# A change to a kernel

A Trainium2 kernel in raw Bass. Each change is traced through the code before it is run; then its result is given, and at the end why.

## The kernel

This version passes the check below. Parts that the changes do not touch are left out, as marked.

~~~python
import math
from contextlib import ExitStack
import concourse.bass as bass
from concourse import mybir
def audio_tower(nc, t, out):
    f32 = mybir.dt.float32
    f32r = mybir.dt.float32r
    ALU = mybir.AluOpType
    ACT = mybir.ActivationFunctionType
    AX = mybir.AxisListType.X
    B, L, D = out.shape
    CB = 4
    NCH = B // CB
    NP = NCH // 2
    CT = CB * L
    TOK = B * L
    G = L + 1
    NS = 16
    NE = 6
# ... lines 20 to 24 left out
    K = 7
    HEADS = 16
    OH = K * HEADS
    NPART = 11
    LG0 = 400
# ... lines 30 to 33 left out
    SCALE = float(D // HEADS) ** -0.5
    EPS = 1e-5
    HB = 2
    NH = NCH // HB
# ... lines 38 to 45 left out
    with ctx:
        def sb(name, shape, dt=f32):
            return ctx.enter_context(nc.sbuf_tensor("s_" + name, shape, dt))
        def sem(name):
            return ctx.enter_context(nc.semaphore(name))
        xfm = sb("xfm", [128, TOK])
        xnfm = sb("xnfm", [128, TOK])
        H = sb("H", [L, B, D])
        cols = sb("cols", [128, NCOL])
        rows = sb("rows", [128, 4, D])
        ident = sb("ident", [128, 128])
        wprep = sb("wprep", [128, 6, 128])
        w_D = sb("w_D", [128, 128])
        w_mem = sb("w_mem", [128, 128])
        MR = sb("MR", [64, 128])
        keyb = sb("keyb", [64, 1])
        unused = sb("unused", [128, 2])
        mem_b = sb("mem_b", [128, 1])
        stat = sb("stat", [L, 2, CB, 6])
        mv = sb("mv", [L, 2, CB, 2])
        rs2 = sb("rs2", [L, 2, 2, CB])
        rstd, rstd2 = rs2[:, :, 0], rs2[:, :, 1]
        pa2 = sb("pa2", [L, 2, 2, CB])
        pa = pa2[:, :, 0]
        mhalf2 = sb("mhalf2", [L, 2, CB])
        mhalf = mhalf2[:, 0]
        inv2 = sb("inv2", [L, CB])
        xs = sb("xs", [L, 2, CB, D])
        smallw = sb("smallw", [128, 32])
        A_pos = sb("A_pos", [128, NS])
        A_inj = sb("A_inj", [128, NS])
        A_half = sb("A_half", [128, NS])
# ... lines 78 to 84 stand in the diff
        XD = D + 4
# ... lines 86 to 92 stand in the diff
            taken[0] = 0
        def take(*shape, parts=128):
            n = 1
            for s in shape:
                n *= s
            view = R[0:parts, taken[0]:taken[0] + n]
            taken[0] += n
            assert taken[0] <= R_COLS
            if len(shape) > 1:
                ax = "abcd"[:len(shape)]
                view = view.rearrange("p (" + " ".join(ax) + ") -> p " + " ".join(ax),
                                      **{x: s for x, s in zip(ax, shape)})
            return view
        def bank(b, parts=128, n=CT):
            return psum[0:parts, b, 0:n]
        def bank_tm(b):
            return psum[0:L, b, 0:CB * D].rearrange("p (j d) -> p j d", j=CB)
        wload = sem("wload")
        stage_done = sem("stage_done")
# ... lines 112 to 118 left out
        def wait_apart(eng, s, value):
            eng.wait_ge(s, value)
            if not isinstance(value, int):
                eng.sem_inc(apart, 1)
        class Tally:
            def __init__(self, eng, s):
                self.eng, self.sem, self.base, self.n = eng, s, 0, 0
            def add(self, ins):
                self.n += 1
                return ins.then_inc(self.sem, 1)
            def wait(self, apart=False):
                (wait_apart(self.eng, self.sem, self.base + self.n) if apart
                 else self.eng.wait_ge(self.sem, self.base + self.n))
            def loop(self, trips, per):
                start = self.base + self.n
                with self.eng.Fori(0, trips) as i:
                    self.base, self.n = start + i * per, 0
                    yield i
                    assert self.n == per, (self.n, per)
# ... lines 138 to 144 stand in the diff
            return tile[:, bass.ds(c * CB, CB), :]
        def col(name, k=0):
            return cols[:, at[name] + k:at[name] + k + 1]
        class Norm:
            def __init__(self, tag, n):
                self.n = n
                self.var_ready = sem(tag + "_var_ready")
                self.rstd_ready = sem(tag + "_rstd_ready")
# ... lines 153 to 155 left out
                self.xT_free = sem(tag + "_xT_free")
        def norm_stats(dve, nm, step, src, u, two=False):
            for j in range(CB):
                step.add(dve.bn_stats(stat[:, u, j, :], src[:, j, :]))
            step.wait(True)
            for j in range(CB):
                ins = dve.bn_aggr(mv[:, u, j, :], stat[:, u, j, :])
            if two:
                step.add(ins)
                step.wait(True)
                var = mv[:, u, :, 1]
                step.add(dve.tensor_scalar(pa2[:, u, 0, :], var, EPS, None, ALU.add))
                step.add(dve.tensor_scalar(pa2[:, u, 1, :], var, 1.0 + EPS, EPS * EPS, ALU.mult, ALU.add))
                step.wait()
                step.add(dve.reciprocal(inv2[:, :], pa2[:, u, 0, :]))
                step.wait()
                ins = dve.tensor_tensor(pa2[:, u, 1, :], pa2[:, u, 1, :], inv2[:, :], ALU.mult)
            ins.then_inc(nm.var_ready, 1)
# ... lines 174 to 182 left out
        def norm_apply(dve, nm, u, c, two=False):
            dve.wait_ge(nm.xT_ready, nm.n * (c + 1))
            if two:
                dve.wait_ge(nm.xs1_ready, c + 1)
            for j in range(CB):
                ins = dve.tensor_scalar(xs[:, u, j, :], H[:, bass.ds(c * CB + j, 1), :].rearrange("p a d -> p (a d)"),
                                        mv[:, u, j, 0:1], rstd[:, u, j:j + 1], ALU.subtract, ALU.mult)
            ins.then_inc(nm.xs_ready, 1)
        def norm_second(act, nm, u, c, keep=None):
            wait_apart(act, nm.xs_ready, c + 1)
            if keep is None:
                wait_apart(act, nm.xT_ready, nm.n * (c + 1))
            for j in range(CB):
                dst = xs1[:, u, j, :]
                if keep is not None:
                    dst = keep[:, bass.ds(c * CB + j, 1), :].rearrange("p a d -> p (a d)")
                ins = act.activation(dst, xs[:, u, j, :], ACT.Identity, scale=rstd2[:, u, j:j + 1], bias=0.0)
            ins.then_inc(nm.xs1_ready, 1)
        def norm_transposes(pe, nm, u, c, banks):
            for w in range(nm.n):
                if w:
                    pe.wait_ge(nm.xs1_ready, c + 3)
                else:
                    pe.wait_ge(nm.xs_ready, c + 1)
                pe.wait_ge(nm.xT_free, nm.n * c + w + 1)
                b = banks[w if nm.n == 2 else u]
                for j in range(CB):
                    ins = pe.transpose(psum[:, b, j * L:(j + 1) * L], (xs1 if w else xs)[:, u, j, :], ident[0:L, 0:L])
                ins.then_inc(nm.xT_ready, 1)
        def norm_copies(act, nm, u, c, banks, scale=None, bias=None, dst=xfm, hi=None):
            for w in range(nm.n):
                wait_apart(act, nm.xT_ready, 2 * nm.n + nm.n * c + w + 1)
                b = banks[w if nm.n == 2 else u]
                if w == 0:
                    if nm.n == 1 and hi is not None:
                        act.activation(fm(hi, u), bank(b), ACT.Copy)
                    ins = act.activation(dst[:, u] if dst is lgx else fm(dst, c), bank(b), ACT.Copy)
                else:
                    act.activation(fm(hi, c), bank(b), ACT.Identity, scale=scale, bias=bias)
                    ins = act.activation(fm(xnfm, c), bank(b), ACT.Identity, scale=scale, bias=bias)
                ins.then_inc(nm.xT_free, 1)
# ... lines 224 to 229 left out
        fill_done = sem("fill_done")
# ... lines 231 to 246 left out
        bufB = take(2, TOK)
        bufC = take(2, TOK)
# ... lines 249 to 255 left out
        split_lo = sb("split_lo", [128, NE * FF], f32r)
        w_hi, w_lo = (x[:, 0:8 * D].rearrange("p (s u k d) -> p s u k d", s=2, u=2, k=2) for x in (split_hi, split_lo))
        v1_hi, v1_lo = (x[:, :].rearrange("p (e f) -> p e f", e=NE) for x in (split_hi, split_lo))
        xn_hi = sb("xn_hi", [128, TOK], f32r)
        xn_lo = sb("xn_lo", [128, TOK], f32r)
        w_hi_ready, w_split, x_split = sem("w_hi_ready"), sem("w_split"), sem("x_split")
        part = sb("part", [128, 2, NH])
        mean = sb("mean", [128, 2])
        skip_b = sb("skip_b", [128, 1])
# ... lines 265 to 267 left out
        bc_free = sem("bc_free")
        Y_zero, Y_added = sem("Y_zero"), sem("Y_added")
        th_ready, ea_ready, ra_ready = sem("th_ready"), sem("ea_ready"), sem("ra_ready")
        th_free, ea_free, ra_free = sem("th_free"), sem("ea_free"), sem("ra_free")
# ... lines 272 to 277 stand in the diff
        cF = take(2, CT)
        lgx = take(2, CT)
        lg = take(B, NE, parts=L)
        nC = Norm("c", 1)
        hm_mm = sem("hm_mm")
        sig_ready = sem("sig_ready")
        hm_free = sem("hm_free")
        cF_ready = sem("cF_ready")
        cT_ready = sem("cT_ready")
        cT_free = sem("cT_free")
        lg_mm, lg_free = sem("lg_mm"), sem("lg_free")
        BP = 2 * CB
        ex = take(B, NE, parts=L)
        cand = take(B, NE, parts=L)
        r1 = take(B, parts=L)
        r2 = take(B, parts=L)
# ... lines 294 to 302 left out
        before = take(L, parts=L)
# ... lines 304 to 306 left out
        token = take(B, XD - D, parts=L)
# ... lines 308 to 320 left out
        ids = take(NTILE).bitcast(mybir.dt.uint32)
        tile_e = sb("tile_e", [1, NTILE], mybir.dt.int32)
        rt_const, token_ready, ones_ready = sem("rt_const"), sem("token_ready"), sem("ones_ready")
        cnt_mm, cum_ready, cnt_read = sem("cnt_mm"), sem("cum_ready"), sem("cnt_read")
# ... lines 325 to 331 stand in the diff
        w12_ready = sem("w12_ready")
        scat_done = sem("scat_done")
        xt_ready = [sem("xt_ready0"), sem("xt_ready1")]
        xT_mm = sem("xT_mm")
# ... lines 336 to 426 left out
        def _(sp):
# ... lines 428 to 430 left out
            sp.dma_start(ident[:, :], t["ident"]).then_inc(ident_ready, 16)
# ... lines 432 to 434 left out
            sp.dma_start(wprep[:, 0:3, :], t["w_full"]).then_inc(wload, 16)
            sp.dma_start(wprep[0:64, 3, :], t["key_WT"]).then_inc(wload, 16)
            sp.dma_start(wprep[0:64, 4, 0:64], t["M_T"]).then_inc(wload, 16)
            sp.dma_start(wprep[0:64, 5, :], t["recall_W"]).then_inc(wload, 16)
            sp.dma_start(keyb[:, :], t["key_b"]).then_inc(wload, 16)
            sp.dma_start(smallw[:, 0:NE + NPART], t["smallw"]).then_inc(wload, 16)
            sp.dma_start(prio[:, :], t["prio"]).then_inc(wload, 16)
            sp.dma_start(wBC[:, :, :, :], t["wBC"][0]).then_inc(wBC_ready, 16)
            with sp.Fori(1, NP) as i:
                for u in range(2):
                    sp.wait_ge(y_mm, i * 2 + u + 1)
                    sp.dma_start(xg[:, u], t["xg"][bass.ds(i * 2 + u, 1)].rearrange("a p j n -> (a p) j n"))\
                        .then_inc(xg_ready[u], 16)
            def load_pair(i):
                sp.wait_ge(w_split, i)
# ... lines 450 to 464 stand in the diff
                              (rpb_w, "rpb_w"), (posc, "posc")):
                sp.dma_start(dst, t[name]).then_inc(wE_ready, 16)
            for dst, name in ((v1, "v1"), (v2, "v2"), (v2b, "v2b"), (b1b, "b1b"), (b2T, "b2T"), (pwT, "pwT"),
                              (diag, "diag"), (ones4, "ones4")):
                sp.dma_start(dst, t[name]).then_inc(wF_ready, 16)
            sp.wait_ge(tile_ready, 2)
            x_at = [sp.alloc_register("x_at0"), sp.alloc_register("x_at1")]
            sp.wait_ge(scat_done, 16 * B)
            with sp.Fori(0, NTILE // 2) as i:
                for u in range(2):
                    sp.reg_load(x_at[u], tile_x[0:1, bass.ds(i * 2 + u, 1)])
                    sp.wait_ge(id_ready, i * 2 + u + 1)
                    sp.dma_start(xt[:, u], x_sorted[bass.ds(sp.snap(x_at[u], min_val=0, max_val=XROWS - TS), TS)])\
# ... lines 478 to 490 left out
            for u in range(2):
                sp.wait_ge(out_done[u], 16 * (NP + 1))
        @block.gpsimd
        def _(pool):
# ... lines 495 to 512 left out
            def split_x(c):
                pool.wait_ge(nA.xT_free, 2 + 2 * c + 2)
# ... lines 515 to 525 left out
            pool.memset(Y[:, :], 0.0).then_inc(Y_zero, 1)
            pool.wait_ge(Y_zero, 1)
            def add_state(n, u, first=False):
                wait_apart(pool, prod_ready, n + 3)
                if not first:
                    wait_apart(pool, Y_added, 16 * n)
                pool.dma_start(Y[:, :], bufC[:, u], accum_op=ALU.add, max_dma_last_dim=TOK // 2 * 4)\
                    .then_inc(Y_added, 16)
            def mean_of(n, u):
                wait_apart(pool, bc_free, NH + (n * 2 + 1) * NH)
# ... lines 536 to 546 left out
            for i in step.loop(NPAIR - 2, 2 * 2):
                for u in range(2):
                    mean_of(i * 2 + 2 + u, u)
                for u in range(2):
# ... lines 551 to 557 stand in the diff
            def scatter(i, lo, hi):
                for b in range(i * BP + lo, i * BP + hi):
# ... lines 560 to 579 stand in the diff
            for n in range(NTILE):
                pool.wait_ge(id_ready, 2 + n + 1)
                pool.wait_ge(ot_ready, n + 3)
                pool.indirect_dma_start(y_rows, bass.IndirectOffsetOnAxis(ap=ids[:, n:n + 1], axis=0),
# ... lines 584 to 586 left out
            stage_end(pool, 4)
# ... lines 588 to 642 left out
        def _(act):
# ... lines 644 to 647 left out
            act.activation(A_pos[:, :], cols[:, at["A_log"]:at["A_log"] + NS], ACT.Exp).then_inc(prep_act, 1)
            act.sem_inc(y_fm_ready, 2)
            act.sem_inc(nA.xT_free, 2)
            def load_table(func, k):
                act.activation(unused[:, k:k + 1], ident[:, 0:1], func)
# ... lines 653 to 658 left out
            def embed_norm(c):
# ... lines 660 to 663 left out
                for j in range(CB):
                    ins = act.activation(yn[:, u, j, :], bank_tm(2 + u)[:, j, :], ACT.Identity,
                                         scale=rstd0[:, u, j:j + 1], bias=nmr0[:, u, j:j + 1])
                ins.then_inc(yT_free, 1)
            def softplus(c):
# ... lines 669 to 672 left out
                act.activation(d, d, ACT.Ln, bias=1.0, scale=1.0).then_inc(delta_act, 1)
# ... lines 674 to 684 left out
            act.sem_inc(nA.xs1_ready, 2)
# ... lines 686 to 706 left out
            act.sem_inc(bc_free, NH)
# ... lines 708 to 718 left out
            def exp_plus(n, u):
                wait_apart(act, ra_free, n + 1)
# ... lines 721 to 731 left out
            def silus(i, us=(0, 1), first=False):
                for u in us:
                    n = i * 2 + u
                    act.wait_ge(prod_ready, n + 1)
                    for h in range(NH):
                        wait_apart(act, bc_mm, n * 2 * NH + h + 1)
                        act.activation(group(bufB, u, h), psum[:, h * HB:(h + 1) * HB, 0:CT], ACT.Silu,
                                       bias=cols[:, bass.ds(n + at["B_b"], 1)], scale=1.0,
                                       accum_out=part[:, u, h:h + 1]).then_inc(bc_free, 1)
                    if not first:
                        act.wait_ge(Y_added, 16 * n - 16)
                    for h in range(NH):
                        wait_apart(act, bc_mm, n * 2 * NH + NH + h + 1)
                        act.activation(group(bufC, u, h), psum[:, h * HB:(h + 1) * HB, 0:CT], ACT.Silu,
                                       bias=cols[:, bass.ds(n + at["C_b"], 1)], scale=1.0).then_inc(bc_free, 1)
            act.wait_ge(delta_act, 2 * NCH)
            tanh(0, 0)
            first_plus(NP, NCH).then_inc(ra_ready, 1)
# ... lines 750 to 755 left out
            with act.Fori(0, NPAIR // 2 - 1) as i:
                for s in range(2):
                    decays(i * 2 + s + 1)
                    weights_hi(i * 2 + s + 2, s)
# ... lines 760 to 787 stand in the diff
            stage_end(act, 3)
            act.sem_inc(hid_ready, 2)
            act.sem_inc(ot_ready, 2)
            def gelu(t, u):
                act.wait_ge(hT_mm, t + 1)
                act.wait_ge(h_mm, t + 3)
                act.activation(hid[:, u], psum[:, 2 + u, 0:HID], ACT.Gelu).then_inc(hid_ready, 1)
            def rows_out(t, u, stored=None):
# ... lines 796 to 798 left out
                act.activation(ot[:, u], psum[:, 6 + u, 0:D], ACT.Copy).then_inc(ot_ready, 1)
# ... lines 800 to 811 left out
            act.sem_inc(nE.xT_free, 2)
            act.mul(qb, col("qkv_b"), SCALE).then_inc(qb_ready, 1)
            act.wait_ge(qb_ready, 1)
            norm_copies(act, nE, 1, 0, (7, 7))
            act.sem_inc(nF.xT_free, 2)
            act.sem_inc(f_free, 2)
            def gelus(f, lo, hi):
                if not 0 <= f < NCH:
                    return
                for layer, e, j in FFN[lo:hi]:
                    if layer == 1:
# ... lines 823 to 826 left out
                        act.activation(fh[0:kk, e % 3, j], bank(j % 2 if e % 2 == 0 else (j + 1) % 2, kk), ACT.Gelu,
                                       bias=col("b1", 2 * e + j) if j < 2 else b1b[:, e:e + 1], scale=1.0)\
                            .then_inc(f_free, 1)
            def qkv_out(c):
                for k, b in enumerate((6, 7, 3)):
                    act.wait_ge(qkv_mm, c * 3 + k + 1)
                    act.activation(qkv[:, c % 2, k], bank(b), ACT.Identity,
                                   bias=qb if k == 0 else col("qkv_b", k),
                                   scale=SCALE if k == 0 else 1.0).then_inc(qkv_ready, 1)
            def scores_out(c):
                act.wait_ge(S_mm, 4 * (c + 1))
                act.activation(S_fm, bank(3, OH), ACT.Copy).then_inc(S_ready, 1)
# ... lines 839 to 843 left out
            def shares_out(c):
                act.wait_ge(PT_ready, c + 1)
                act.activation(P_hi[:, c % 2], bank(3, OH), ACT.Copy).then_inc(P_hi_ready, 1)
# ... lines 847 to 868 left out
        def _(dve):
# ... lines 870 to 885 left out
            dve.tensor_scalar(A_c[:, :], A_c[:, :], 0.5, None, ALU.mult).then_inc(A_ready, 1)
# ... lines 887 to 920 left out
            def stream_norm(c):
                dve.wait_ge(nA.rstd_ready, c + 1)
# ... lines 923 to 932 left out
            def memory_weight():
                dve.wait_ge(prep_mm, 1)
                dve.tensor_copy(MR[:, :], psum[0:64, 7, 0:D]).then_inc(prep_cp, 1)
            def memory_bias():
                dve.wait_ge(prep_mm, 2)
                step.add(dve.tensor_copy(w_mem[:, :], psum[:, 7, 0:D]))
                dve.tensor_tensor(mem_b[:, :], psum[:, 7, D:D + 1], col("recall_b"), ALU.add).then_inc(prep_read, 1)
# ... lines 940 to 968 left out
            dve.sem_inc(th_free, 2)
            dve.sem_inc(ea_free, 1)
            dve.sem_inc(ra_free, 2)
            dve.sem_inc(prod_ready, 2)
# ... lines 973 to 981 left out
            def drive(n, u):
                dve.wait_ge(ea_free, n + 2)
                dve.wait_ge(mean_ready, n + 1)
                dve.scalar_tensor_tensor(bufB[:, u], bufB[:, u], mean[:, u:u + 1], th[:, u],
                                         ALU.subtract, ALU.mult).then_inc(th_free, 1)
            def recur(n, u):
                step.wait()
                dve.wait_ge(th_free, 2 + n + 1)
                dve.tensor_tensor_scan(bufB[:, u], ra[:, u], bufB[:, u], 0.0, ALU.mult, ALU.add).then_inc(ra_free, 1)
            def read_out(n, u):
                dve.wait_ge(ra_free, 2 + n + 1)
# ... lines 993 to 998 stand in the diff
                recur(n, 0)
                if weights:
                    weights_lo(i + 1, s)
                read_out(n, 0)
                drive(n + 1, 1)
                recur(n + 1, 1)
# ... lines 1005 to 1011 stand in the diff
            injection(0, 0)
            decay(0, 0)
            drive(0, 0)
            recur(0, 0)
            read_out(0, 0)
# ... lines 1017 to 1023 left out
            read_out(1, 1)
            injection(3, 1)
            decay(3, 1)
            for i in step.loop(NPAIR // 2 - 1, 2 * 2 * 2):
# ... lines 1028 to 1063 stand in the diff
                return x.rearrange("p (e o) -> p e o", o=1).to_broadcast([L, NE, BP])
            def tt(o, a, b, op):
                step.add(dve.tensor_tensor(o, a, b, op))
                step.wait()
            order = prio[0:L, 0:NE].rearrange("p (o e) -> p o e", o=1)
            def choose(i):
                at8 = bass.ds(i * BP, BP)
                lg8, c8, m1, m3 = lg[:, at8, :], cand[:, at8, :], r1[:, at8], r3[:, at8]
                oh8, cum8 = (x[:, bass.ds(i, 1)].rearrange("p a e k -> p (a e) k") for x in (ohE, cum))
                dve.wait_ge(lg_mm, i * 2 + 4)
                step.add(dve.tensor_copy(lg8.rearrange("p (u j) e -> p u (j e)", u=2),
                                         psum[0:L, 6:8, LG0:LG0 + CB * NE]))
                step.wait()
                dve.sem_inc(lg_free, 2)
                step.add(dve.tensor_reduce(m1, lg8, AX, ALU.max))
                step.wait()
                tt(c8, lg8, by_seq(m1), ALU.is_equal)
                tt(c8, c8, order.to_broadcast([L, BP, NE]), ALU.mult)
                step.add(dve.tensor_reduce(m3, c8, AX, ALU.max))
                step.wait()
                tt(oh8.rearrange("p e k -> p k e"), c8, by_seq(m3), ALU.is_equal)
                dve.tensor_tensor_scan(cum8.rearrange("p e k -> p (e k)"), rest.rearrange("p e k -> p (e k)"),
                                       oh8.rearrange("p e k -> p (e k)"), 0.0, ALU.mult, ALU.add).then_inc(cum_ready, 1)
                step.add(dve.tensor_tensor(ohS, oh8, by_expert(sign), ALU.mult))
            def place(i):
                cum8 = cum[:, bass.ds(i, 1)].rearrange("p a e k -> p (a e) k")
                dve.wait_ge(cum_ready, i + 1)
                dve.wait_ge(cnt_mm, i + 1)
                dve.tensor_tensor(rank, cum8, by_expert(psum[0:L, 0, LG0:LG0 + NE]), ALU.add).then_inc(cnt_read, 1)
                dve.wait_ge(cnt_read, i + 1)
                step.wait()
# ... lines 1095 to 1130 stand in the diff
            step.add(dve.tensor_reduce(n_tiles, over, AX, ALU.add))
            step.wait()
            step.add(dve.tensor_tensor_scan(start[:, 1:1 + NE], ones[0:1, 0:NE], n_tiles, 0.0, ALU.mult, ALU.add))
            step.wait()
# ... lines 1135 to 1146 left out
            dve.tensor_tensor(lg, lg, by_seq(r1, B), ALU.subtract).then_inc(rt_a, 1)
# ... lines 1148 to 1165 left out
            dve.sem_inc(id_ready, 2)
            def tile_in(t, u):
                dve.wait_ge(xT_mm, t + 3)
                dve.tensor_copy(ids[:, bass.ds(t, 1)], xt[:, u, D:D + 1]).then_inc(id_ready, 1)
                dve.wait_ge(h_mm, t + 1)
                dve.tensor_scalar(xeT[:, u], psum[:, u, 0:TS], col("ffn_gamma"), None, ALU.mult).then_inc(xeT_ready, 1)
            def hidden_copy(t, u):
                dve.wait_ge(o_mm, t + 1)
                dve.wait_ge(hT_mm, t + 3)
                dve.tensor_copy(hidT[:, u].rearrange("p j t -> p (j t)"), psum[:, 4 + u, 0:HID]).then_inc(hidT_ready, 1)
# ... lines 1176 to 1191 left out
            def normed_e(c):
                dve.wait_ge(nE.rstd_ready, c + 1)
                norm_apply(dve, nE, 1 - c % 2, c)
            def normed_f(c):
                dve.wait_ge(nF.rstd_ready, c + 1)
                norm_apply(dve, nF, c % 2, c)
            dve.sem_inc(fo_free, 2)
            dve.sem_inc(facc_add, 2)
            for u in range(2):
                dve.sem_inc(out_done[u], 16)
# ... lines 1202 to 1238 left out
            def store_chunk(g):
# ... lines 1240 to 1243 left out
                dve.tensor_tensor(fo[:, g % 2], bank_tm(7), seqs(H, g), ALU.add).then_inc(out_ready, 1)
# ... lines 1245 to 1280 left out
            def split_stream(c):
                dve.wait_ge(nF.xT_free, c + 3)
# ... lines 1283 to 1385 left out
        def _(pe):
            pe.sem_inc(y_mm, 2)
            pe.sem_inc(yT_ready, 2)
            pe.sem_inc(nA.xT_ready, 4)
            pe.sem_inc(yT_free, 2)
# ... lines 1391 to 1412 left out
            def delta(c):
                pe.wait_ge(nA.xT_free, 2 + 2 * c + 2)
                pe.wait_ge(delta_read, c + 1)
                pe.matmul(bank(6 + c % 2), wprep[:, 1, :], fm(xnfm, c), start=True, stop=True).then_inc(delta_mm, 1)
            def to_fm(nm, i, banks):
                for u in range(2):
                    norm_transposes(pe, nm, u, i * 2 + u, banks)
            pe.sem_inc(delta_read, 2)
# ... lines 1421 to 1423 left out
            for c in range(NCH + 3):
# ... lines 1425 to 1430 left out
                if c == 2:
                    pe.wait_ge(prep_cp, 1)
                    pe.matmul(psum[:, 7, 0:D], wprep[0:64, 3, :], MR[:, :], start=True, stop=True)
                    pe.matmul(psum[:, 7, D:D + 1], MR[:, :], keyb[:, :], start=True, stop=True).then_inc(prep_mm, 1)
# ... lines 1435 to 1448 left out
            def states(i, s, first=False):
                for u in range(2):
# ... lines 1451 to 1453 left out
                    for k in range(2):
                        for h in range(NH):
                            if first and u == 0 and k == 0 and h == NH - 1:
                                pe.wait_ge(delta_read, 2 + NCH)
                            pe.wait_ge(bc_free, n * 2 * NH + k * NH + h + 1)
                            for c in range(h * HB, (h + 1) * HB):
                                a, b = c * CT, (c + 1) * CT
                                pe.matmul(bank(c), w_hi[:, s, u, k, :], xn_lo[:, a:b], start=True, stop=False)
                                pe.matmul(bank(c), w_lo[:, s, u, k, :], xn_hi[:, a:b], start=False, stop=False)
                                ins = pe.matmul(bank(c), w_hi[:, s, u, k, :], xn_hi[:, a:b], start=False, stop=True)
# ... lines 1464 to 1466 left out
            states(1, 1)
            with pe.Fori(1, NPAIR // 2) as i:
                states(i * 2, 0)
                states(i * 2 + 1, 1)
# ... lines 1471 to 1512 stand in the diff
                    pe.wait_ge(cum_ready, i + 1)
                if i:
                    pe.wait_ge(cnt_read, i)
                pe.matmul(n, ones, first_n, start=True, stop=False)
                for k in range(i):
                    ins = pe.matmul(n, ones, cum[:, k, :, BP - 1], start=False, stop=(total and k == i - 1))
# ... lines 1519 to 1539 stand in the diff
                pe.wait_ge(xt_ready[u], 8 * (t - u) + 16)
                pe.transpose(psum[:, u, 0:TS], xt[:, u, 0:D], ident[:, :]).then_inc(xT_mm, 1)
            e_new = [pe.alloc_register("e_new0"), pe.alloc_register("e_new1")]
            e_old = [pe.alloc_register("e_old0"), pe.alloc_register("e_old1")]
            def next_expert(t, u, keep=True):
                if keep:
                    pe.reg_mov(e_old[u], e_new[u])
                pe.reg_load(e_new[u], tile_e[0:1, bass.ds(t, 1)])
            def expert(reg):
                return pe.snap(reg, min_val=0, max_val=NE - 1)
            def layer1(t, u, e):
                pe.wait_ge(xeT_ready, t + 1)
                pe.wait_ge(hid_ready, t + 1)
                pe.matmul(psum[:, 2 + u, 0:HID], xeT[:, u], w1[:, bass.ds(e, 1), :].rearrange("p a h -> p (a h)"),
# ... lines 1554 to 1567 left out
            for s in (xT_mm, h_mm, hT_mm, o_mm):
                pe.sem_inc(s, 2)
# ... lines 1570 to 1594 left out
            pe.sem_inc(nE.xT_ready, 2)
            norm_transposes(pe, nE, 1, 0, (7, 7))
            pe.wait_ge(wE_ready, 6 * 16)
            pe.sem_inc(nF.xT_ready, 2)
            pe.sem_inc(fo_mm, 3)
            def ffn(f, lo, hi):
                if not 0 <= f < NCH:
                    return
                for layer, e, j in FFN[lo:hi]:
                    kk = D if j < 2 else FR
                    if layer == 1:
# ... lines 1606 to 1612 left out
                        pe.matmul(o, w_hi_, fm(xn_hi, f % 2), start=False, stop=True).then_inc(f_mm, 1)
# ... lines 1614 to 1630 left out
            def qkv_of(c):
                pe.wait_ge(nE.xT_free, c + 3)
                if c:
                    pe.wait_ge(pb_free, c * K)
                for k, b in enumerate((6, 7, 3)):
                    pe.matmul(bank(b), w_qkv[:, k, :], fm(xfm, c), start=True, stop=True).then_inc(qkv_mm, 1)
# ... lines 1637 to 1668 left out
            def spread_out(c, o):
# ... lines 1670 to 1681 left out
                pe.matmul(bank(6 + o % 2), spread_r[:, o, :], P_hi[:, c % 2], start=False, stop=True).then_inc(pb_mm, 1)
# ... lines 1683 to 1733 left out
def kernel(**inp):
# ... lines 1735 to 1738 left out
    B, S, C = a["x"].shape
    L = (S - 16) // 8 + 1
    G, D, CB, NS, NE, K, HEADS = L + 1, 128, 4, 16, 6, 7, 16
# ... lines 1742 to 1760 left out
    t["ident"] = np.eye(128, dtype=f)
# ... lines 1762 to 1766 left out
    t["key_b"] = a["L0_attn_key_b"].reshape(64, 1)
    t["smallw"] = c_(np.concatenate([a["L0_ffn_w_gating"], a["L1_ffn_router_w"].T], axis=1))
    t["prio"] = c_(np.broadcast_to(np.arange(16, 0, -1).astype(f)[None], (128, 16)))
    TOK = B * L
    NTILE = (TOK + NE * 127) // 128
    NTILE += NTILE % 2
    NTHR = -(-TOK // 128)
    RX = TOK + 128
    spare = NTILE - TOK // 128
    XROWS = NE // 2 * RX + spare * 128
# ... lines 1777 to 1782 stand in the diff
    low = np.arange(NE) // 2 * RX
    first_n = np.where(s > 0, low - 1, -(low + RX)).astype(f)
    t["before"] = np.triu(np.ones((L, L), f), 1)
    t["first_n"] = np.zeros((L, NE), f)
    t["first_n"][0] = first_n
    t["sign"] = c_(np.broadcast_to(s.astype(f)[None], (L, NE)))
    t["thr"] = (first_n[:, None] + 128 * np.arange(NTHR)[None]).astype(f)[None]
    t["tile_no"] = np.arange(NTILE).astype(f)[None]
    t["tile_at"] = (np.where(s > 0, low, low + RX - 128)[None] - empty[:, None]
                    + 128 * s[None] * np.arange(NTILE)[:, None]).astype(f)[None]
    t["tile_rest"] = empty.astype(f)[None]
# ... lines 1794 to 1796 left out
    bw = a["L0_attn_B_W"].reshape(D, D, NS).transpose(2, 0, 1)
    cw = a["L0_attn_C_W"].reshape(D, D, NS).transpose(2, 0, 1)
# ... lines 1799 to 1823 left out
    parts = [(6,), (5, 1), (4, 2), (4, 1, 1), (3, 3), (3, 2, 1), (3, 1, 1, 1), (2, 2, 2), (2, 2, 1, 1),
             (2, 1, 1, 1, 1), (1, 1, 1, 1, 1, 1)]
# ... lines 1826 to 1839 left out
~~~

## The check

Each version is built for the chip and then run in the instruction-level simulator with its race detector on. The run must end, and the outputs must be finite and agree with the reference within bounds. A version can fail by a data race, a semaphore race, a deadlock, NaN or inf, wrong values, a read of memory that it has not written, or a refusal by the build. The simulator fills memory that was never written with NaN and refuses most reads of bytes that still belong to an earlier tile.

## Change 1, to the kernel above

~~~diff
--- before.py
+++ after.py
@@ -78,7 +78,8 @@
         A_neg = sb("A_neg", [128, NS])
         A_c = sb("A_c", [128, NS])
         gate = sb("gate", [L, B])
-        slot = sb("slot", [L, B], mybir.dt.uint32)
+        LS = -(-L // 16) * 16
+        slot = sb("slot", [LS, B], mybir.dt.uint32)
         R_COLS = 10 * TOK + 1
         R = sb("R", [128, R_COLS])
         psum = ctx.enter_context(nc.psum_tensor("psum", [128, 8, 512], f32))
@@ -86,7 +87,7 @@
         RX = TOK + TS
         EMPTY = NE // 2 * RX
         XROWS = EMPTY + (NTILE - TOK // TS) * TS
-        x_sorted = nc.dram_tensor("x_sorted", (XROWS, XD), f32, kind="Internal").ap()
+        x_sorted = nc.dram_tensor("x_sorted", (XROWS + (LS - L) * B, XD), f32, kind="Internal").ap()
         y_rows = nc.dram_tensor("y_rows", (TOK + XROWS, D), f32, kind="Internal").ap()
         taken = [0]
         def fresh():
@@ -138,7 +139,7 @@
                 self.base, self.n = start + trips * per, 0
         def stage_end(eng, k):
             eng.drain().then_inc(stage_done, 1)
-            eng.wait_ge(stage_done, 4 * (k - 1))
+            eng.wait_ge(stage_done, 4 * (k - 2))
         def fm(tile, c):
             return tile[:, bass.ds(c * CT, CT)]
         def seqs(tile, c):
@@ -272,6 +273,7 @@
         mean_ready = sem("mean_ready")
         prod_ready = sem("prod_ready")
         skip_mm = sem("skip_mm")
+        last_read, y_summed = sem("last_read"), sem("y_summed")
         fresh()
         Y = xnfm
         sig = take(2, CT)
@@ -325,7 +327,7 @@
         tile_ready, slot_ready, id_ready = sem("tile_ready"), sem("slot_ready"), sem("id_ready")
         w1 = take(NE, HID)
         w2 = take(NE, HT, D)
-        XN = take(B, XD, parts=L)
+        XN = take(B, XD, parts=LS)
         xt = take(2, XD)
         xeT = take(2, TS)
         ot = take(2, D)
@@ -450,15 +452,17 @@
                 sp.dma_start(wBC[:, :, :, :], t["wBC"][bass.ds(i, 1)].rearrange("a p u k d -> (a p) u k d"))\
                     .then_inc(wBC_ready, 16)
             load_pair(1)
-            sp.dma_start(x_sorted.rearrange("(p a) d -> p (a d)", p=128),
+            sp.dma_start(slot[L:LS, :].bitcast(f32), t["unread"]).then_inc(fill_done, 16)
+            sp.dma_start(x_sorted[0:XROWS].rearrange("(p a) d -> p (a d)", p=128),
                          t["x_init"].rearrange("(p a) d -> p (a d)", p=128)).then_inc(fill_done, 16)
             with sp.Fori(2, NPAIR) as i:
                 load_pair(i)
-            sp.wait_ge(stage_done, 4)
+            sp.wait_ge(last_read, NH)
             for dst, name in ((token, "token"), (before, "before"), (first_n, "first_n"),
                               (rest, "rest"), (sign, "sign"), (thr, "thr"), (tile_no, "tile_no"),
                               (tile_at, "tile_at"), (tile_rest, "tile_rest")):
                 sp.dma_start(dst, t[name]).then_inc(rt_const, 16)
+            sp.wait_ge(skip_mm, NH)
             sp.dma_start(w1, t["w1"]).then_inc(w12_ready, 16)
             sp.dma_start(w2, t["w2"]).then_inc(w12_ready, 16)
             for dst, name in ((w_qkv, "w_qkv"), (w_proj, "w_proj"), (sel, "sel"), (spread, "spread"),
@@ -551,7 +555,6 @@
                     add_state(i * 2 + 2 + u, u)
             mean_of(NS - 2, 0)
             mean_of(NS - 1, 1)
-            stage_end(pool, 2)
             def rstd_c(c):
                 pool.wait_ge(nC.var_ready, c + 1)
                 norm_pool(pool, nC, step, c % 2, c, nC.rstd_ready, True)
@@ -560,20 +563,22 @@
                     pool.indirect_dma_start(x_sorted, bass.IndirectOffsetOnAxis(ap=slot[:, b:b + 1], axis=0),
                                             XN[:, b, :], None).then_inc(scat_done, 16)
             pool.wait_ge(rt_const, 9 * 16)
-            pool.tensor_copy(XN[:, :, D:XD], token).then_inc(token_ready, 1)
+            pool.wait_ge(skip_mm, NH)
+            pool.tensor_copy(XN[0:L, :, D:XD], token).then_inc(token_ready, 1)
             pool.wait_ge(token_ready, 1)
-            pool.wait_ge(fill_done, 16)
-            for c in range(4):
-                rstd_c(c)
+            pool.wait_ge(fill_done, 2 * 16)
+            rstd_c(0)
+            rstd_c(1)
+            rstd_c(2)
             for i in range(NP):
                 pool.wait_ge(nC.xs1_ready, 2 + 2 * i + 2)
                 pool.wait_ge(slot_ready, i + 1)
-                if i < NP - 2:
-                    scatter(i, 0, 1)
-                    rstd_c(2 * i + 4)
-                    scatter(i, 1, 2)
-                    rstd_c(2 * i + 5)
+                if i < NP - 1:
+                    scatter(i, 0, 2)
+                    rstd_c(2 * i + 3)
                     scatter(i, 2, BP)
+                    if i < NP - 2:
+                        rstd_c(2 * i + 4)
                 else:
                     scatter(i, 0, BP)
             stage_end(pool, 3)
@@ -760,28 +765,34 @@
                     silus(i * 2 + s + 1)
             decays(NPAIR - 1)
             silus(NPAIR - 1)
-            stage_end(act, 2)
+            load_table(ACT.Sigmoid, 0)
+            for h in range(NH):
+                act.wait_ge(skip_mm, h + 1)
+                act.activation(Y[:, h * HB * CT:(h + 1) * HB * CT].rearrange("p (s n) -> p s n", s=HB),
+                               psum[:, h * HB:(h + 1) * HB, 0:CT], ACT.Identity, bias=skip_b[:, 0:1], scale=1.0)\
+                    .then_inc(y_summed, 1)
             act.sem_inc(nC.xT_free, 2)
-            def gates(i):
-                for u in range(2):
-                    act.wait_ge(hm_mm, i * 2 + u + 1)
-                    act.wait_ge(hm_free, i * 2 + u + 1)
-                    act.activation(sig[:, u], bank(2 + u), ACT.Sigmoid, bias=col("gate_b"), scale=1.0)\
-                        .then_inc(sig_ready, 1)
-            def logits_in(i):
-                for u in range(2):
-                    norm_second(act, nC, u, i * 2 + u, XN[:, :, 0:D])
-                for u in range(2):
-                    act.wait_ge(lg_mm, i * 2 + u + 1)
-                    norm_copies(act, nC, u, i * 2 + u, (6, 7), dst=lgx)
+            def gate_of(c):
+                act.wait_ge(hm_mm, c + 1)
+                act.wait_ge(hm_free, c + 1)
+                act.activation(sig[:, c % 2], bank(2 + c % 2), ACT.Sigmoid, bias=col("gate_b"), scale=1.0)\
+                    .then_inc(sig_ready, 1)
+            def logits_in(c):
+                act.wait_ge(lg_mm, c + 1)
+                norm_copies(act, nC, c % 2, c, (6, 7), dst=lgx)
+            def stream_row(c):
+                norm_second(act, nC, c % 2, c, XN[0:L, :, 0:D])
             act.sem_inc(nC.xs1_ready, 2)
-            gates(0)
-            gates(1)
-            with act.Fori(1, NP - 1) as i:
-                gates(i + 1)
-                logits_in(i - 1)
-            logits_in(NP - 2)
-            logits_in(NP - 1)
+            gate_of(0)
+            gate_of(1)
+            for i in range(NP):
+                for c in (2 * i + 2, 2 * i + 3):
+                    if c < NCH:
+                        gate_of(c)
+                for c in (2 * i, 2 * i + 1):
+                    logits_in(c)
+                for c in (2 * i, 2 * i + 1):
+                    stream_row(c)
             act.wait_ge(rt_a, 1)
             act.activation(ex, lg, ACT.Exp).then_inc(rt_b, 1)
             load_table(ACT.Gelu, 0)
@@ -993,6 +1004,14 @@
                 dve.wait_ge(bc_free, NH + (n * 2 + 2) * NH)
                 dve.scalar_tensor_tensor(bufC[:, u], bufB[:, u], A_c[:, bass.ds(n, 1)], bufC[:, u],
                                          ALU.mult, ALU.mult).then_inc(prod_ready, 1)
+            def last_read_out():
+                n = NS - 1
+                dve.wait_ge(ra_free, 2 + n + 1)
+                dve.wait_ge(bc_free, NH + (n * 2 + 2) * NH)
+                for h in range(NH):
+                    a, b = h * HB * CT, (h + 1) * HB * CT
+                    dve.scalar_tensor_tensor(bufC[:, 1, a:b], bufB[:, 1, a:b], A_c[:, n:n + 1], bufC[:, 1, a:b],
+                                             ALU.mult, ALU.mult).then_inc(last_read, 1)
             def pair(i, s, more=True, weights=True):
                 n = i * 2
                 drive(n, 0)
@@ -1005,7 +1024,9 @@
                 if more:
                     injection(n + 2, 0)
                     decay(n + 2, 0)
-                read_out(n + 1, 1)
+                    read_out(n + 1, 1)
+                else:
+                    last_read_out()
                 if more:
                     injection(n + 3, 1)
                     decay(n + 3, 1)
@@ -1028,36 +1049,31 @@
                 pair(i * 2 + 1, 0)
                 pair(i * 2 + 2, 1)
             pair(NPAIR - 1, 0, False, False)
-            dve.wait_ge(Y_added, 16 * (NS - 2))
-            for h in range(NH):
-                dve.wait_ge(skip_mm, h + 1)
-                y3 = Y[:, h * HB * CT:(h + 1) * HB * CT].rearrange("p (s n) -> p s n", s=HB)
-                dve.scalar_tensor_tensor(y3, psum[:, h * HB:(h + 1) * HB, 0:CT], skip_b[:, 0:1], y3, ALU.add, ALU.add)
-            stage_end(dve, 2)
+            dve.wait_ge(last_read, NH)
             dve.sem_inc(hm_free, 2)
             dve.sem_inc(cT_free, 2)
             dve.sem_inc(lg_free, 2)
-            def memory_read(i):
-                for u in range(2):
-                    c = i * 2 + u
-                    dve.wait_ge(sig_ready, c + 1)
-                    dve.wait_ge(cT_ready, c + 1)
-                    step.add(dve.scalar_tensor_tensor(cF[:, u], bank(u), mem_b[:, 0:1], sig[:, u], ALU.add, ALU.mult))
-                    step.wait()
-                    dve.sem_inc(hm_free, 1)
-                    dve.tensor_tensor(cF[:, u], cF[:, u], fm(Y, c), ALU.add).then_inc(cF_ready, 1)
-            def onto_stream(i):
-                for u in range(2):
-                    c = i * 2 + u
-                    dve.wait_ge(cT_ready, c + 3)
-                    step.add(dve.tensor_tensor(seqs(H, c), bank_tm(4 + u), seqs(H, c), ALU.add))
-                    step.wait()
-                    dve.sem_inc(cT_free, 1)
-                    norm_stats(dve, nC, step, seqs(H, c), u, True)
-            def normed(i):
-                for u in range(2):
-                    dve.wait_ge(nC.rstd_ready, i * 2 + u + 1)
-                    norm_apply(dve, nC, u, i * 2 + u, True)
+            def memory_read(c):
+                if not c < NCH:
+                    return
+                u = c % 2
+                dve.wait_ge(sig_ready, c + 1)
+                dve.wait_ge(cT_ready, c + 1)
+                step.add(dve.scalar_tensor_tensor(cF[:, u], bank(u), mem_b[:, 0:1], sig[:, u], ALU.add, ALU.mult))
+                step.wait()
+                dve.sem_inc(hm_free, 1)
+                dve.tensor_tensor(cF[:, u], cF[:, u], fm(Y, c), ALU.add).then_inc(cF_ready, 1)
+            def onto_stream(c):
+                if not c < NCH:
+                    return
+                dve.wait_ge(cT_ready, c + 3)
+                step.add(dve.tensor_tensor(seqs(H, c), bank_tm(4 + c % 2), seqs(H, c), ALU.add))
+                step.wait()
+                dve.sem_inc(cT_free, 1)
+                norm_stats(dve, nC, step, seqs(H, c), c % 2, True)
+            def normed(c):
+                dve.wait_ge(nC.rstd_ready, c + 1)
+                norm_apply(dve, nC, c % 2, c, True)
             def by_seq(x, n=BP):
                 return x.rearrange("p (b o) -> p b o", o=1).to_broadcast([L, n, NE])
             def by_expert(x):
@@ -1095,36 +1111,27 @@
                 tt(rank, rank, ohS, ALU.mult)
                 step.add(dve.tensor_reduce(r2[:, 0:BP], rank.rearrange("p e k -> p k e"), AX, ALU.add))
                 step.wait()
-                dve.tensor_copy(slot[:, bass.ds(i * BP, BP)], r2[:, 0:BP]).then_inc(slot_ready, 1)
+                dve.tensor_copy(slot[0:L, bass.ds(i * BP, BP)], r2[:, 0:BP]).then_inc(slot_ready, 1)
             def per_tile(x, n=NE):
                 return x.rearrange("p (o e) -> p o e", o=1).to_broadcast([1, NTILE, n])
-            memory_read(0)
-            onto_stream(0)
-            memory_read(1)
-            normed(0)
-            onto_stream(1)
             step.add(dve.memset(ones, 1.0))
             step.add(dve.memset(start[:, 0:1], 0.0))
             step.wait()
             dve.sem_inc(ones_ready, 1)
-            dve.wait_ge(rt_const, 9 * 16)
-            before_1 = step.n
-            memory_read(2)
-            choose(0)
-            normed(1)
-            place(0)
-            onto_stream(2)
-            for i in step.loop(NP - 3, step.n - before_1):
-                memory_read(i + 3)
-                choose(i + 1)
-                normed(i + 2)
-                place(i + 1)
-                onto_stream(i + 3)
-            choose(NP - 2)
-            normed(NP - 1)
-            place(NP - 2)
-            choose(NP - 1)
-            place(NP - 1)
+            memory_read(0)
+            memory_read(1)
+            onto_stream(0)
+            for i in range(NP):
+                onto_stream(2 * i + 1)
+                normed(2 * i)
+                memory_read(2 * i + 2)
+                normed(2 * i + 1)
+                memory_read(2 * i + 3)
+                onto_stream(2 * i + 2)
+                if i == 0:
+                    dve.wait_ge(rt_const, 9 * 16)
+                choose(i)
+                place(i)
             dve.wait_ge(cnt_mm, NP + 1)
             tt(over, psum[0:1, 0, LG0:LG0 + NE].rearrange("p (e o) -> p e o", o=1).to_broadcast([1, NE, NTHR]),
                thr, ALU.is_gt)
@@ -1471,42 +1478,44 @@
             pe.wait_ge(bc_free, NH + 2 * NH * NS)
             for c in range(NCH):
                 pe.matmul(bank(c), w_D[:, :], xfm[:, c * CT:(c + 1) * CT], start=True, stop=False)
-            for u in range(2):
-                pe.wait_ge(prod_ready, NS + 1 + u)
-                for c in range(NCH):
-                    ins = pe.matmul(bank(c), ident[:, :], bufC[:, u, c * CT:(c + 1) * CT], start=False, stop=(u == 1))
-                    if u == 1 and c % HB == HB - 1:
-                        ins.then_inc(skip_mm, 1)
-            stage_end(pe, 2)
+            pe.wait_ge(Y_added, 16 * (NS - 2))
+            for c in range(NCH):
+                pe.matmul(bank(c), ident[:, :], fm(Y, c), start=False, stop=False)
+            pe.wait_ge(prod_ready, NS + 1)
+            for c in range(NCH):
+                pe.matmul(bank(c), ident[:, :], bufC[:, 0, c * CT:(c + 1) * CT], start=False, stop=False)
+            for h in range(NH):
+                pe.wait_ge(last_read, h + 1)
+                for c in range(h * HB, (h + 1) * HB):
+                    ins = pe.matmul(bank(c), ident[:, :], bufC[:, 1, c * CT:(c + 1) * CT], start=False, stop=True)
+                ins.then_inc(skip_mm, 1)
             pe.sem_inc(cT_ready, 2)
             pe.sem_inc(nC.xT_ready, 2)
-            def read_memory(i):
-                for u in range(2):
-                    c = i * 2 + u
-                    pe.wait_ge(hm_free, c + 1)
-                    pe.matmul(bank(u), w_mem[:, :], fm(Y, c), start=True, stop=True)
-                    pe.matmul(bank(2 + u), wprep[:, 2, :], fm(Y, c), start=True, stop=True).then_inc(hm_mm, 1)
-            def memory_tm(i):
-                for u in range(2):
-                    c = i * 2 + u
-                    pe.wait_ge(cF_ready, c + 1)
-                    pe.wait_ge(cT_free, c + 1)
-                    for j in range(CB):
-                        ins = pe.transpose(bank_tm(4 + u)[:, j, :], cF[:, u, j * L:(j + 1) * L], ident[:, :])
-                    ins.then_inc(cT_ready, 1)
-            def logits(i):
-                for u in range(2):
-                    c = i * 2 + u
-                    pe.wait_ge(nC.xT_free, 2 + c + 1)
-                    pe.wait_ge(lg_free, c + 1)
-                    for j in range(CB):
-                        ins = pe.matmul(psum[0:L, 6 + u, LG0 + j * NE:LG0 + (j + 1) * NE],
-                                        lgx[:, u, j * L:(j + 1) * L], smallw[:, 0:NE], start=True, stop=True)
-                    ins.then_inc(lg_mm, 1)
+            def read_memory(c):
+                if not c < NCH:
+                    return
+                u = c % 2
+                pe.wait_ge(hm_free, c + 1)
+                pe.wait_ge(y_summed, max(2, c // HB + 1))
+                pe.matmul(bank(u), w_mem[:, :], fm(Y, c), start=True, stop=True)
+                pe.matmul(bank(2 + u), wprep[:, 2, :], fm(Y, c), start=True, stop=True).then_inc(hm_mm, 1)
+            def memory_tm(c):
+                if not c < NCH:
+                    return
+                pe.wait_ge(cF_ready, c + 1)
+                pe.wait_ge(cT_free, c + 1)
+                pe.wait_ge(y_summed, 3)
+                for j in range(CB):
+                    ins = pe.transpose(bank_tm(4 + c % 2)[:, j, :], cF[:, c % 2, j * L:(j + 1) * L], ident[:, :])
+                ins.then_inc(cT_ready, 1)
+            def logits(c):
+                pe.wait_ge(nC.xT_free, 2 + c + 1)
+                pe.wait_ge(lg_free, c + 1)
+                for j in range(CB):
+                    ins = pe.matmul(psum[0:L, 6 + c % 2, LG0 + j * NE:LG0 + (j + 1) * NE],
+                                    lgx[:, c % 2, j * L:(j + 1) * L], smallw[:, 0:NE], start=True, stop=True)
+                ins.then_inc(lg_mm, 1)
             pe.sem_inc(lg_mm, 2)
-            read_memory(0)
-            memory_tm(0)
-            read_memory(1)
             def counts(i, total=False):
                 n = psum[0:L, 0, LG0:LG0 + NE]
                 if not total:
@@ -1519,21 +1528,26 @@
                 if not total:
                     ins = pe.matmul(n, before, cum[:, i, :, BP - 1], start=False, stop=True)
                 ins.then_inc(cnt_mm, 1)
+            read_memory(0)
+            read_memory(1)
+            memory_tm(0)
             memory_tm(1)
             read_memory(2)
-            to_fm(nC, 0, (6, 7))
-            logits(0)
-            pe.wait_ge(rt_const, 9 * 16)
-            pe.wait_ge(ones_ready, 1)
+            read_memory(3)
+            pe.wait_ge(y_summed, NH)
             for i in range(NP):
-                if i + 2 < NP:
-                    memory_tm(i + 2)
-                if i + 3 < NP:
-                    read_memory(i + 3)
+                norm_transposes(pe, nC, 0, 2 * i, (6, 7))
+                memory_tm(2 * i + 2)
+                logits(2 * i)
+                norm_transposes(pe, nC, 1, 2 * i + 1, (6, 7))
+                logits(2 * i + 1)
+                memory_tm(2 * i + 3)
+                if i == 0:
+                    pe.wait_ge(rt_const, 9 * 16)
+                    pe.wait_ge(ones_ready, 1)
                 counts(i)
-                if i + 1 < NP:
-                    to_fm(nC, i + 1, (6, 7))
-                    logits(i + 1)
+                read_memory(2 * i + 4)
+                read_memory(2 * i + 5)
             counts(NP, True)
             stage_end(pe, 3)
             def tile_in(t, u):
@@ -1777,6 +1791,8 @@
     t["x_init"] = np.zeros((XROWS, D + 4), f)
     t["x_init"][:, D] = TOK + np.arange(XROWS)
     empty = NE // 2 * RX + 128 * np.maximum(np.arange(NTILE) - TOK // 128, 0)
+    LS = -(-L // 16) * 16
+    t["unread"] = (XROWS + np.arange((LS - L) * B).astype(np.uint32)).reshape(LS - L, B).view(f)
     t["token"] = np.zeros((L, B, 4), f)
     t["token"][:, :, 0] = np.arange(B)[None] * L + np.arange(L)[:, None]
     s = np.where(np.arange(NE) % 2 == 0, 1, -1)
~~~

### Trace

1. Hunks in order.
- `slot` and `XN` get `LS` partitions; `x_sorted` gets `(LS - L) * B` more rows.
- `stage_end` waits for `4 * (k - 2)`.
- New semaphores `last_read`, `y_summed`.
- sp: DMA of `t["unread"]` into `slot[L:LS, :]` on `fill_done`; the `stage_done` wait becomes `last_read >= NH` (constants) and `skip_mm >= NH` (w1, w2, later weights).
- pool: `stage_end(pool, 2)` removed; `skip_mm` wait; `fill_done >= 32`; `rstd_c` and `scatter` reordered.
- act: `stage_end(act, 2)` removed; writes `Y` from banks 0..7; gates, logits and stream rows go per chunk.
- dve: `last_read_out`; `Y` sum and `stage_end(dve, 2)` removed; new chunk order.
- pe: adds `Y` by identity matmul; `y_summed` waits; new chunk order.
- Host: `t["unread"]`.

2. Sizes. `bank(c)` for `c in range(NCH)` and the pairs `h * HB:(h + 1) * HB` point to NCH = 8, so B = 32, NP = 4, NH = 4. `n=CT` fits 512 and the logits sit at `LG0 = 400`, so 4L ≤ 400. The value of L is not printed. The name `audfeat512` would give L = (512 − 16)//8 + 1 = 63 and LS = 64, one extra partition.

3. Stage counting. Stage 2 is removed on pool, act, dve and pe. `stage_end(., 3)` becomes the first barrier and waits for 4·1 = 4; stage 4 waits for 8. Each count is one increment per engine per barrier, so the values are met.

4. The end of the scan. dve increments `last_read` four times, once per h. pe opens each bank with `w_D` (`start=True`). It then waits for `Y_added >= 16 * (NS - 2)` = 224, the value the removed dve line used, and adds `Y`, then `bufC[:, 0]` after `prod_ready >= 17`. `prod_ready` starts at 2 and gains one per `read_out` for n = 0..14, which gives 17. `bufC[:, 1]` for group h follows `last_read >= h + 1`. Each bank holds one group, opened once. Does act overwrite `Y` while pe reads it? act waits for `skip_mm >= h + 1`, attached to a matmul issued after all `fm(Y, c)` matmuls. The Trainium skill, "TensorE: Matmul & The Clock Gate", states that matmuls complete in program order, so the write follows the reads.

5. Reuse of `R` after `fresh()`. `bufB` and `bufC` take 2·TOK each; the takes before them are left out. `skip_mm >= 4` implies `last_read >= 4` and the end of pe's `bufC` reads, so w1, w2 and pool's `token` copy into `XN` are ordered. The constants wait only for `last_read >= 4`, while pe may still read `bufC`. Do they overlap `bufC`? They lie near the start of `R`, after `sig`, `cF`, `lgx` (6·CT = 0.75 TOK), `lg`, `ex` and `cand`. Their exact offsets and the position of `bufC` depend on omitted lines, so this stays open. dve's memsets of `ones` and `start` follow `dve.wait_ge(last_read, NH)` and rest on the same unseen layout.

6. PSUM hand-over. `read_memory(0)` writes banks 0 and 2 after `y_summed >= 2`, when banks 0..3 are evacuated. `memory_tm` writes banks 4 and 5 after `y_summed >= 3`. `pe.wait_ge(y_summed, NH)` precedes the first transposes into banks 6 and 7. `read_memory(c)` reads `fm(Y, c)` after `y_summed >= c // 2 + 1`: c = 4 needs 3 and c = 7 needs 4. dve's read of `fm(Y, c)` follows `sig_ready`, which follows `hm_mm`. All these accesses are covered.

7. Progress, first trips. pe: `read_memory(0)` and `(1)` (`hm_free` preset to 2). act: `gate_of(0)`, `(1)`. dve: `memory_read(0)`, `(1)`, giving `hm_free` = 4 and `cF_ready` = 2. pe: `memory_tm(0)`, `(1)`, giving `cT_ready` = 4, then `read_memory(2)`, `(3)`. act: gates 2 and 3. dve: `onto_stream(0)`, `(1)`; pool `rstd_c(0)`, `(1)`; `normed(0)` needs `xT_ready >= 1` (preset 2). pe: transposes 0, then `memory_tm(2)` needs `cF_ready >= 3` from `memory_read(2)`, which directly follows `normed(0)`. `logits(0)` needs `xT_free >= 3` from act's `logits_in(0)`. dve's `onto_stream(2)` needs `cT_ready >= 5`, already given. `choose(0)` needs `lg_mm >= 4`, reached after `logits(1)`. pe's `memory_tm(3)` needs `cT_free >= 4`, reached at `onto_stream(1)`. No cycle forms.

8. Pool against dve. pool runs `rstd_c(2)` on `var_ready >= 3`, then waits for `xs1_ready >= 4` and `slot_ready >= 1`. Neither needs `rstd_c(3)`. For i = 0 it runs `rstd_c(3)` and `(4)`; i = 1 runs 5 and 6; i = 2 runs 7. `rstd_c(4)` needs `onto_stream(4)`, which follows `normed(3)`, which needs of pool only `rstd_c(3)`. All eight chunks are served.

9. Is `rstd2[:, 0]` overwritten by `rstd_c(2)` before `stream_row(0)` reads it? `onto_stream(2)` waits only for `cT_ready >= 5`. pe gives that at `memory_tm(2)`, after transposes 0, with no dependence on act's `stream_row(0)`. act runs `logits_in(0)` and `logits_in(1)` first, and the latter needs `normed(1)`. `rstd_c(2)` shows only `nC.var_ready >= 3`. In the passing code `rstd_c(2)` ran upfront and `rstd_c(4)` after `xs1_ready >= 4`, although `norm_second` for chunk 2 also read that slot, so `norm_pool` must hold its own `xs1_ready` guard or the old chain supplied the order. Its body is left out, so this question cannot be closed from the printed lines. With such a guard, `stream_row(0)` needs nothing from `rstd_c(2)`, so no deadlock would follow.

10. `xs` reuse. `normed(c)` waits for `xs1_ready >= c + 1`; with the preset of 2, `normed(2)` needs `stream_row(0)` complete. Bank 0: `counts(i)` follows `cum_ready >= i + 1`, after `memory_read(2i + 2)`. `read_memory(2i + 4)` then writes bank 0 columns 0:CT while dve's `place(i)` reads columns 400:406 of the same bank. It waits only for `hm_free >= 2i + 5`, already met. For i = 0, `cnt_mm` releases `place(0)` and pe goes straight on to `read_memory(4)`. The Trainium skill, "PSUM — Partial Sum Buffer", states that two engines on one bank and quadrant collide even on disjoint columns. No `cnt_read` wait is printed in `read_memory`, so this pair is unordered for i = 0 and 1. In the passing code the same pairing existed in a form: `counts(i)` to `read_memory(i + 4)` passed through `memory_tm` and `to_fm`, whose waits came after `place(i)` on dve. That chain is gone.

11. The scatter now reads `XN[:, b, :]` over LS partitions. Writers cover only `XN[0:L]`. Partitions L..LS−1 hold earlier-stage data of `R` from 128-partition buffers, probably written but stale, and go to the spare rows named by `unread`. `slot[L:LS]` is loaded before `fill_done >= 32`. An unwritten-memory read is possible where no earlier take covered those columns.

12. Weighing. No deadlock was found. The bank 0 pair in step 10, pe's `read_memory(4)` matmul against dve's `place(0)` read, has no ordering line and occurs on every schedule. The `rstd2` question and the stale `XN` read rank below it, since both depend on omitted lines. The forecast is a data race as a PSUM bank conflict, provided the detector works by bank and not by byte.

Verdict before the run: it fails with a data race (chance of passing: 40 in 100).

### Result

The version failed with a data race.

~~~text
PsumBankConflict: PSUM bank conflict (core 0): DVE READ(psum) and the earlier PE WRITE(psum) both use PSUM bank 0, partitions 0-31, and nothing orders them: the earlier instruction is PE instruction #1014 and engine DVE is only synchronized with PE instructions through #1013.
Prior Instruction I-5727 :  PE Matmult wait:S[y_summed]>=3 out=[dt.float32@psum_set:[[4096, 128], [1, 368]]] in=[dt.float32@s_xnfm_set+1472:[[2944, 128], [1, 368]], dt.float32@s_w_mem_set:[[128, 128], [1, 128]]] start_tensor_calc=True stop_tensor_calc=True tile_size=(128, 128) tile_position=(0, 0) 
Current Instruction I-3141 : DVE TensorTensor wait:S[cnt_mm]>=1 out=[dt.float32@s_R_set+3344:[[29441, 92], [1, 48]]] in=[dt.float32@s_R_set+3152:[[29441, 92], [1, 48]], dt.float32@psum_set+400:[[4096, 92], [1, 6], [0, 8]]] op=AluOpType.add  update:S[cnt_read]++1
~~~

## Trying a fix

Step 10 found this fault. PE #1014 is the `w_mem` matmul of `read_memory(4)` into bank 0; I-3141 is the `cnt_mm >= 1` read in `place(0)`. The repair makes PE wait for `cnt_read` in each trip before `read_memory(2 * i + 4)`, which also covers `place(1)`.

~~~diff
--- before.py
+++ after.py
@@ -1547,4 +1547,5 @@
                     pe.wait_ge(ones_ready, 1)
                 counts(i)
+                pe.wait_ge(cnt_read, i + 1)
                 read_memory(2 * i + 4)
                 read_memory(2 * i + 5)
~~~

The increment of `cnt_read` is attached to the `place(i)` read, so PE rewrites bank 0 only after that read completes. No cycle forms: `place(i)` needs `counts(i)` and chunks up to 2i + 3, all issued earlier on PE, and `counts(NP, True)` already waits for `cnt_read` to reach NP. The stale `XN` partitions and the left-out guard in `norm_pool` could still hide a second fault, but passing is more likely. Chance of passing: 80 in 100.

The patched version passed the check.

The run confirms that the conflict is gone and no second fault showed; a chip was not used. The patch cures the fault. It gives up overlap of `read_memory(4)` to `(7)` with `place`, including the odd calls, which write banks 1 and 3. For i = 2 and 3 the added wait has no `read_memory` to guard. The forecast's worry about `norm_pool` was a guess at left-out lines, and no run tested it alone.

## Why change 1 failed

The Trainium skill, "PSUM — Partial Sum Buffer", gives the rule: two engines on one bank and quadrant collide even on disjoint columns. On a chip the harm comes if the two overlap: status 1004 and mostly wrong reads, here wrong scatter rows.

In the passing kernel no `read_memory` followed a `counts`: with NP = 4 the test `if i + 3 < NP` holds only for i = 0, so `read_memory(3)` was issued before `counts(0)`.

The trace in hindsight. The forecast was right; step 10 named the pair. Step 2 guessed "L = 63 and LS = 64, one extra partition": the message shows L = 92, CT = 368, TOK = 2944, so LS = 96, four extra. Step 10 is false in "the same pairing existed in a form": with NP = 4 the old loop never issued `read_memory(i + 4)`, so the change creates the pair. Its "It waits only for `hm_free >= 2i + 5`" leaves out the `y_summed` wait, which is the one the message shows; it was met too and orders nothing against `place`. Steps 5, 9 and 11 rested on left-out lines; the patched version keeps that code unchanged, and the check raised nothing there.

To carry over. When a PSUM access can now follow the instruction that releases another engine's PSUM access, check whether the two use the same bank and quadrant, whatever the columns. If they do, find the wait in front of the later one, on the other access's completion semaphore or on one whose increment is ordered after that completion.
